# Residual LoRA gated MLP, then residual per-sequence channel mixing

A Trainium2 kernel in raw Bass, and a series of changes to it. Each change is traced through the code, then its result is given.

The kernel handles 16 tiles of 128 rows, four sequences of 32 channels each: a SiLU-gated MLP with per-sequence LoRA, then a per-sequence 32 × 32 channel mix, each added to its input. Sync loads the weights in 18 pieces through the ring `landing`, and GpSimd gathers the adapter and mix rows. ScalarE writes a float32r high part of each MLP and LoRA operand, VectorE subtracts it to get the low part, and TensorE forms the high-high, high-low and low-high products; the kernel uses eight PSUM banks. Tile 0 is unrolled with the weight splits between its steps, and tiles 1 to 15 run in one loop per engine (sync's starts at 2), in which the down-LoRA, mix and output of tile t - 1 are finished during tile t. Counting semaphores order the engines, most raised once per tile or once per section.

## The reference

~~~python
import numpy as np
import jax
import jax.numpy as jnp
def _softmax(x, axis=-1):
    return jax.nn.softmax(x, axis=axis)
def _gelu(x):
    return jax.nn.gelu(x, approximate=True)
def _silu(x):
    return jax.nn.silu(x)
def _sigmoid(x):
    return jax.nn.sigmoid(x)
def _layernorm(x, axis=-1, eps=1e-05):
    m = jnp.mean(x, axis=axis, keepdims=True)
    v = jnp.var(x, axis=axis, keepdims=True)
    return (x - m) / jnp.sqrt(v + eps)
def _scatter_add(tgt, idx, src, axis=0):
    return tgt.at[idx].add(src)
def _segment_sum(src, seg, n):
    return jax.ops.segment_sum(src, seg, n)
kernel_name = 'mk_cond_resid_d2_seqx_r8_4ebedf'
def setup_inputs(seed: int=0):
    np.random.seed(seed)
    _w = jnp.asarray
    def _rec_inputs():
        import jax
        import jax.numpy as jnp
        _rk = jax.random.key(seed)
        x = 7.22e-05 + 1 * jax.random.normal(jax.random.fold_in(_rk, 1), (64, 32, 512), jnp.float32)
        _lenS = 32 - jax.random.randint(jax.random.fold_in(_rk, 7), (64,), 0, max(1, 32 // 4) + 1, jnp.int32)
        _lenS2 = 32 - jax.random.randint(jax.random.fold_in(_rk, 8), (64,), 0, max(1, 32 // 4) + 1, jnp.int32)
        itok_B_2_6 = jax.random.randint(jax.random.fold_in(_rk, 11), (64,), 2, 7, jnp.int32)
        itok_B_0_15 = jax.random.randint(jax.random.fold_in(_rk, 12), (64,), 0, 16, jnp.int32)
        return (x, itok_B_2_6, itok_B_0_15)
    x, itok_B_2_6, itok_B_0_15 = _rec_inputs()
    def _L0_cond_setup():
        import jax, jax.numpy as jnp
        import numpy as np
        B, N, H, F = (4, 64, 512, 1376)
        L, R, RANK = (1, 16, 16)
        SCALE = 0.5
        key = jax.random.key(seed)
        ks = jax.random.split(key, 12)
        nrm = lambda k, shape, fan: jax.random.normal(k, shape, jnp.float32) * fan ** (-0.5)
        inp = {'x': jax.random.normal(ks[0], (B, N, H), jnp.float32), 'W_gate': nrm(ks[1], (F, H), H), 'W_up': nrm(ks[2], (F, H), H), 'W_down': nrm(ks[3], (H, F), F), 'A_gate': nrm(ks[4], (L, R, RANK, H), H), 'B_gate': nrm(ks[5], (L, R, F, RANK), RANK), 'A_up': nrm(ks[6], (L, R, RANK, H), H), 'B_up': nrm(ks[7], (L, R, F, RANK), RANK), 'A_down': nrm(ks[8], (L, R, RANK, F), F), 'B_down': nrm(ks[9], (L, R, H, RANK), RANK), 'lora_indices': jax.random.randint(ks[10], (B,), 0, R), 'layer_idx': 0}
        return inp
    _L0_cond_all = _L0_cond_setup()
    _L0_cond_in = {k: v for k, v in _L0_cond_all.items() if k in ('W_gate', 'W_up', 'W_down', 'A_gate', 'B_gate', 'A_up', 'B_up', 'A_down', 'B_down')}
    del _L0_cond_all
    def _L1_cond_setup():
        import jax, jax.numpy as jnp
        import numpy as np
        B, C, T = (64, 32, 512)
        S, D = (16, 32)
        key = jax.random.key(seed)
        k1, k2, k3 = jax.random.split(key, 3)
        x = jax.random.normal(k1, (B, C, T), dtype=jnp.float32)
        condition = jax.random.randint(k2, (B,), 0, S, dtype=jnp.int64)
        bound = float(np.sqrt(6.0 / C))
        weights = jax.random.uniform(k3, (S, C, D), dtype=jnp.float32, minval=-bound, maxval=bound)
        return {'x': x, 'condition': condition, 'weights': weights}
    _L1_cond_all = _L1_cond_setup()
    _L1_cond_in = {k: v for k, v in _L1_cond_all.items() if k in ('weights',)}
    del _L1_cond_all
    return {'x': x, 'itok_B_2_6': itok_B_2_6, 'itok_B_0_15': itok_B_0_15, 'L0_cond_W_gate': _L0_cond_in['W_gate'], 'L0_cond_W_up': _L0_cond_in['W_up'], 'L0_cond_W_down': _L0_cond_in['W_down'], 'L0_cond_A_gate': _L0_cond_in['A_gate'], 'L0_cond_B_gate': _L0_cond_in['B_gate'], 'L0_cond_A_up': _L0_cond_in['A_up'], 'L0_cond_B_up': _L0_cond_in['B_up'], 'L0_cond_A_down': _L0_cond_in['A_down'], 'L0_cond_B_down': _L0_cond_in['B_down'], 'L1_cond_weights': _L1_cond_in['weights']}
def reference(x, itok_B_2_6, itok_B_0_15, L0_cond_W_gate, L0_cond_W_up, L0_cond_W_down, L0_cond_A_gate, L0_cond_B_gate, L0_cond_A_up, L0_cond_B_up, L0_cond_A_down, L0_cond_B_down, L1_cond_weights):
    import jax
    import jax.numpy as jnp
    def _L0_cond_ref(x, W_gate, W_up, W_down, A_gate, B_gate, A_up, B_up, A_down, B_down, lora_indices, layer_idx):
        import jax, jax.numpy as jnp
        import numpy as np
        B, N, H, F = (4, 64, 512, 1376)
        L, R, RANK = (1, 16, 16)
        SCALE = 0.5
        def lora_add(base, inp, A, B):
            Ab = A[layer_idx][lora_indices]
            Bb = B[layer_idx][lora_indices]
            t = jnp.einsum('bri,bni->bnr', Ab, inp)
            return base + jnp.einsum('bor,bnr->bno', Bb, t) * SCALE
        gate = lora_add(jnp.einsum('bnh,fh->bnf', x, W_gate), x, A_gate, B_gate)
        up = lora_add(jnp.einsum('bnh,fh->bnf', x, W_up), x, A_up, B_up)
        act = jax.nn.silu(gate) * up
        down = lora_add(jnp.einsum('bnf,hf->bnh', act, W_down), act, A_down, B_down)
        return down
    def _L1_cond_ref(x, condition, weights):
        import jax, jax.numpy as jnp
        import numpy as np
        B, C, T = (64, 32, 512)
        S, D = (16, 32)
        W = weights[condition]
        return jnp.einsum('bct,bcd->bdt', x, W)
    x = x + _L0_cond_ref(x, L0_cond_W_gate, L0_cond_W_up, L0_cond_W_down, L0_cond_A_gate, L0_cond_B_gate, L0_cond_A_up, L0_cond_B_up, L0_cond_A_down, L0_cond_B_down, itok_B_2_6, 0)
    x = x + _L1_cond_ref(x, itok_B_0_15, L1_cond_weights)
    return x
_drawn_inputs = setup_inputs
def setup_inputs(seed=0):
    import zlib
    import numpy as np
    out = dict(_drawn_inputs(seed))
    spreads = {}
    factors = {}
    for name, (base, spread) in spreads.items():
        noise = np.random.default_rng([zlib.crc32(name.encode()), seed]).standard_normal(out[name].shape)
        drawn = base * np.exp(spread * noise) if base else spread * noise
        out[name] = jnp.asarray(drawn.astype(out[name].dtype))
    for name, factor in factors.items():
        out[name] = (out[name] * factor).astype(out[name].dtype)
    return out
~~~

## The kernel

This version passes the check below.

~~~python
from contextlib import ExitStack
import concourse.bass as bass
from concourse import mybir
F32 = mybir.dt.float32
F32R = mybir.dt.float32r
I32 = mybir.dt.int32
ALU = mybir.AluOpType
ACT = mybir.ActivationFunctionType
P = 128
SEQS, CH, H = 64, 32, 512
F = 1376
ADAPTERS, RANK = 16, 16
LORA_SCALE = 0.5
TILE_SEQS = P // CH
TILES = SEQS // TILE_SEQS
KH = H // P
RR = TILE_SEQS * RANK
SECTIONS = [(0, 512), (512, 512), (1024, F - 1024)]
NS = len(SECTIONS)
CHUNKS = [(c * P, min(P, F - c * P)) for c in range(-(-F // P))]
NC = len(CHUNKS)
A_GU = KH * 2 * RANK
A_ROW = A_GU + NC * RANK
B_ROW = 2 * F + H
WD = H + RR
HALF = WD // 2
PIECE = 1024
SLOTS = 3
def weight_pieces():
    pieces = []
    for c0, n in SECTIONS:
        for m in ("gate", "up"):
            for half in range(2):
                pieces.append((m, KH * c0 + half * 2 * n, 2 * n))
    for c in range(0, NC, 2):
        if c + 1 < NC and CHUNKS[c + 1][1] == P:
            pieces.append(("down", c, 2))
        else:
            pieces += [("down", i, 1) for i in range(c, min(c + 2, NC))]
    return pieces
PIECES = weight_pieces()
SECTION_PIECES = [4 * (s + 1) for s in range(NS)]
def section_of(chunk):
    return min(chunk // 4, NS - 1)
def build(nc, x, xT, w_gate, w_up, w_down, a_rows, b_rows, mix_rows, which, mult, lane, out):
    with ExitStack() as ctx:
        def sb(name, shape, dt=F32):
            return ctx.enter_context(nc.sbuf_tensor(name, shape, dt))
        def bank(name):
            return ctx.enter_context(nc.psum_tensor(name, [P, 512], F32))
        def sem(name):
            return ctx.enter_context(nc.semaphore(name))
        w_hi = {m: sb(f"w_{m}_hi", [P, KH * F], F32R) for m in ("gate", "up")}
        w_lo = {m: sb(f"w_{m}_lo", [P, KH * F], F32R) for m in ("gate", "up")}
        wd_hi = sb("wd_hi", [P, NC, WD], F32R)
        wd_lo = sb("wd_lo", [P, NC, WD], F32R)
        landing = sb("landing", [P, SLOTS, PIECE])
        a_raw = sb("a_raw", [P, TILE_SEQS, A_ROW])
        a_gu = sb("a_gu", [P, KH, 2, 2 * RR], F32R)
        b_raw = sb("b_raw", [RR, B_ROW])
        b_gu = sb("b_gu", [P, 2 * F], F32R)
        b_dn = sb("b_dn", [P, H], F32R)
        xT_raw = sb("xT_raw", [P, KH * P])
        xT_hi = sb("xT_hi", [P, KH * P], F32R)
        xT_lo = sb("xT_lo", [P, KH * P], F32R)
        x_sb = sb("x_sb", [P, H])
        out_sb = sb("out_sb", [P, H])
        t_mid = sb("t_mid", [P, 2 * RR])
        t_sum = sb("t_sum", [P, 2 * RR])
        t_gu = sb("t_gu", [P, 2, 2 * RR])
        t_dn = sb("t_dn", [P, 2 * RR])
        tT_hi = sb("tT_hi", [P, 2, P], F32R)
        tT_lo = sb("tT_lo", [P, 2, P], F32R)
        tdT_hi = sb("tdT_hi", [P, P], F32R)
        tdT_lo = sb("tdT_lo", [P, P], F32R)
        act = [sb(f"act{i}", [P, 512]) for i in range(2)]
        actT_hi = sb("actT_hi", [P, NC, P], F32R)
        actT_lo = sb("actT_lo", [P, NC, P], F32R)
        mix_raw = sb("mix_raw", [P, CH])
        mix_w = sb("mix_w", [P, P])
        ident = sb("ident", [P, P])
        mask = sb("mask", [P, RR])
        which_sb = sb("which_sb", [P, TILES, TILE_SEQS + 2], I32)
        mult_sb = sb("mult_sb", [P, TILE_SEQS + 2], I32)
        lane_sb = sb("lane_sb", [P, TILE_SEQS + 2], I32)
        scaled = sb("scaled", [P, TILES, TILE_SEQS + 2], I32)
        rows = sb("rows", [P, TILES, TILE_SEQS + 2], I32)
        waited = sb("waited", [1, 1], I32)
        rows_now = sb("rows_now", [P, TILE_SEQS + 1], I32)
        mix_rows_now = sb("mix_rows_now", [P, 1], I32)
        ps_gate = [bank(f"ps_gate{i}") for i in range(2)]
        ps_up = [bank(f"ps_up{i}") for i in range(2)]
        ps_down = [bank(f"ps_down{i}") for i in range(2)]
        ps_turn = bank("ps_turn")
        ps_misc = bank("ps_misc")
        w_landed = [sem(f"w_landed{i}") for i in range(SLOTS)]
        which_landed = sem("which_landed")
        xT_landed = sem("xT_landed")
        x_landed = sem("x_landed")
        a_landed = sem("a_landed")
        b_landed = sem("b_landed")
        mix_landed = sem("mix_landed")
        stored = sem("stored")
        ident_zeroed = sem("ident_zeroed")
        ident_ready = sem("ident_ready")
        mask_zeroed = sem("mask_zeroed")
        mask_ready = sem("mask_ready")
        scaled_ready = sem("scaled_ready")
        rows_ready = sem("rows_ready")
        rows_copied = sem("rows_copied")
        mix_rows_copied = sem("mix_rows_copied")
        w_hi_ready = sem("w_hi_ready")
        xT_hi_ready = sem("xT_hi_ready")
        a_gu_hi_ready = sem("a_gu_hi_ready")
        b_gu_hi_ready = sem("b_gu_hi_ready")
        a_dn_hi_ready = sem("a_dn_hi_ready")
        b_dn_hi_ready = sem("b_dn_hi_ready")
        t_mid_ready = sem("t_mid_ready")
        tT_hi_ready = sem("tT_hi_ready")
        tdT_hi_ready = sem("tdT_hi_ready")
        silu_ready = sem("silu_ready")
        actT_hi_ready = sem("actT_hi_ready")
        w_ready = sem("w_ready")
        xT_ready = sem("xT_ready")
        a_gu_ready = sem("a_gu_ready")
        b_gu_ready = sem("b_gu_ready")
        a_dn_ready = sem("a_dn_ready")
        b_dn_ready = sem("b_dn_ready")
        t_sum_ready = sem("t_sum_ready")
        t_gu_ready = sem("t_gu_ready")
        tT_ready = sem("tT_ready")
        t_dn_ready = sem("t_dn_ready")
        tdT_ready = sem("tdT_ready")
        act_ready = sem("act_ready")
        actT_ready = sem("actT_ready")
        mix_ready = sem("mix_ready")
        h_ready = sem("h_ready")
        out_ready = sem("out_ready")
        t_done = sem("t_done")
        xT_used = sem("xT_used")
        section_done = sem("section_done")
        t_turned = sem("t_turned")
        td_turned = sem("td_turned")
        act_turned = sem("act_turned")
        down_done = sem("down_done")
        down_lora_done = sem("down_lora_done")
        mix_done = sem("mix_done")
        def w_at(w, s, k):
            c0, n = SECTIONS[s]
            return w[:, KH * c0 + k * n:KH * c0 + (k + 1) * n]
        block = ctx.enter_context(nc.Block())
        @block.sync
        def _(sp):
            def load_xT(t):
                sp.dma_start(xT_raw[:, :], xT[bass.ds(t * P, P), :]).then_inc(xT_landed, 16)
            def load_x(t):
                sp.dma_start(x_sb[:, :], x[bass.ds(t * P, P), :]).then_inc(x_landed, 16)
            def store(t):
                sp.wait_ge(out_ready, t + 1)
                sp.dma_start(out[bass.ds(t * P, P), :], out_sb[:, :]).then_inc(stored, 16)
            sp.dma_start(which_sb[:, :, :], which).then_inc(which_landed, 16)
            sp.dma_start(mult_sb[:, :], mult).then_inc(which_landed, 16)
            sp.dma_start(lane_sb[:, :], lane).then_inc(which_landed, 16)
            load_xT(0)
            for n, (m, at, cols) in enumerate(PIECES):
                if n >= SLOTS:
                    sp.wait_ge(w_ready, n - SLOTS + 1)
                slot = landing[:, n % SLOTS, :]
                if m == "down":
                    k = CHUNKS[at][1]
                    sp.dma_start(slot[0:k, 0:cols * H].rearrange("p (c n) -> p c n", n=H),
                                 w_down[at * P:at * P + cols * k, :].rearrange("(c p) n -> p c n", p=k))\
                      .then_inc(w_landed[n % SLOTS], 16)
                else:
                    src = w_gate if m == "gate" else w_up
                    sp.dma_start(slot[:, 0:cols], src[:, at:at + cols]).then_inc(w_landed[n % SLOTS], 16)
            sp.wait_ge(xT_ready, 1)
            load_xT(1)
            load_x(0)
            with sp.Fori(2, TILES) as t:
                sp.wait_ge(xT_ready, t)
                load_xT(t)
                store(t - 2)
                load_x(t - 1)
            for t in (TILES - 2, TILES - 1):
                store(t)
                if t + 1 < TILES:
                    load_x(t + 1)
            sp.wait_ge(stored, 16 * TILES)
        @block.gpsimd
        def _(pool):
            pool.memset(ident[:, :], 0.0).then_inc(ident_zeroed, 1)
            pool.wait_ge(ident_zeroed, 1)
            pool.affine_select(out=ident[:, :], in_=ident[:, :], compare_op=ALU.not_equal, fill=1.0, base=0,
                               pattern=[[-1, P]], channel_multiplier=1).then_inc(ident_ready, 1)
            pool.wait_ge(rows_ready, 1)
            def indirect_after(semaphore, value):
                pool.wait_ge(semaphore, value)
                pool.tensor_tensor(waited[:, :], lane_sb[0:1, 0:1], lane_sb[0:1, 0:1], ALU.add)
            def gathers(t, first=False):
                if not first:
                    pool.wait_ge(a_dn_ready, t)
                    pool.wait_ge(b_dn_ready, t)
                now = rows[:, bass.ds(t, 1), :].rearrange("p o c -> p (o c)")
                pool.tensor_copy(rows_now[:, :], now[:, 0:TILE_SEQS + 1])\
                    .then_inc(rows_copied, 1)
                indirect_after(rows_copied, t + 1)
                for q in range(TILE_SEQS):
                    pool.indirect_dma_start(
                        a_raw[:, q, :], None, a_rows,
                        bass.IndirectOffsetOnAxis(ap=rows_now[:, q:q + 1], axis=0)).then_inc(a_landed, 16)
                pool.indirect_dma_start(
                    b_raw[:, :], None, b_rows,
                    bass.IndirectOffsetOnAxis(ap=rows_now[0:RR, TILE_SEQS:TILE_SEQS + 1], axis=0))\
                    .then_inc(b_landed, 16)
                if not first:
                    pool.wait_ge(mix_ready, t)
                pool.tensor_copy(mix_rows_now[:, :], now[:, TILE_SEQS + 1:TILE_SEQS + 2]).then_inc(mix_rows_copied, 1)
                indirect_after(mix_rows_copied, t + 1)
                pool.indirect_dma_start(
                    mix_raw[:, :], None, mix_rows,
                    bass.IndirectOffsetOnAxis(ap=mix_rows_now[:, :], axis=0))\
                    .then_inc(mix_landed, 16)
            gathers(0, first=True)
            with pool.Fori(1, TILES) as t:
                gathers(t)
        @block.scalar
        def _(sc):
            def hi(dst, src):
                return nc.scalar.activation(dst, src, ACT.Copy)
            def split_x(t, first=False):
                sc.wait_ge(xT_landed, 16 * (t + 1))
                if not first:
                    sc.wait_ge(xT_used, t)
                hi(xT_hi[:, :], xT_raw[:, :]).then_inc(xT_hi_ready, 1)
            def split_a_gu(t, first=False):
                sc.wait_ge(a_landed, 16 * TILE_SEQS * (t + 1))
                if not first:
                    sc.wait_ge(t_done, t)
                hi(a_gu[:, :, 0, :].rearrange("p k (q c) -> p q k c", q=TILE_SEQS),
                   a_raw[:, :, 0:A_GU].rearrange("p q (k c) -> p q k c", k=KH)).then_inc(a_gu_hi_ready, 1)
            def split_b_gu(t, first=False):
                sc.wait_ge(b_landed, 16 * (t + 1))
                if not first:
                    sc.wait_ge(section_done, NS * t)
                hi(b_gu[0:RR, :], b_raw[:, 0:2 * F]).then_inc(b_gu_hi_ready, 1)
            def split_weights(n0, n1):
                for n in range(n0, n1):
                    m, at, cols = PIECES[n]
                    sc.wait_ge(w_landed[n % SLOTS], 16 * (n // SLOTS + 1))
                    slot = landing[:, n % SLOTS, :]
                    if m == "down":
                        k = CHUNKS[at][1]
                        hi(wd_hi[0:k, at:at + cols, 0:H],
                           slot[0:k, 0:cols * H].rearrange("p (c n) -> p c n", n=H)).then_inc(w_hi_ready, 1)
                    else:
                        hi(w_hi[m][:, at:at + cols], slot[:, 0:cols]).then_inc(w_hi_ready, 1)
            def turn_td(t):
                sc.wait_ge(td_turned, t + 1)
                hi(tdT_hi[:, :], ps_turn[:, 0:P]).then_inc(tdT_hi_ready, 1)
            def silu(t, s):
                n = SECTIONS[s][1]
                sc.wait_ge(section_done, NS * t + s + 1)
                if s == 2:
                    sc.wait_ge(act_turned, NS * t + 1)
                nc.scalar.activation(act[s % 2][:, 0:n], ps_gate[s % 2][:, 0:n], ACT.Silu).then_inc(silu_ready, 1)
            def act_hi(t, s):
                sc.wait_ge(act_turned, NS * t + s + 1)
                for c in range(4 * s, min(4 * s + 4, NC)):
                    if CHUNKS[c][1] < P:
                        continue
                    last = c
                c0, m = 4 * s, last + 1 - 4 * s
                i = hi(actT_hi[:, c0:c0 + m, :], ps_turn[:, 0:m * P].rearrange("p (c n) -> p c n", n=P))
                if s == NS - 1:
                    k = CHUNKS[-1][1]
                    i = hi(actT_hi[0:k, NC - 1, :], ps_turn[0:k, m * P:(m + 1) * P])
                i.then_inc(actT_hi_ready, 1)
            def tile(t, first=False):
                if first:
                    split_x(t, first)
                    split_a_gu(t, first)
                    split_weights(0, SECTION_PIECES[0])
                split_b_gu(t, first)
                if not first:
                    turn_td(t - 1)
                sc.wait_ge(t_done, t + 1)
                hi(t_mid[:, :], ps_misc[:, 2 * RR:4 * RR]).then_inc(t_mid_ready, 1)
                sc.wait_ge(t_turned, t + 1)
                hi(tT_hi[:, :, :], ps_turn[:, 0:2 * P].rearrange("p (g n) -> p g n", g=2)).then_inc(tT_hi_ready, 1)
                if first:
                    split_weights(SECTION_PIECES[0], SECTION_PIECES[1])
                silu(t, 0)
                act_hi(t, 0)
                if first:
                    split_weights(SECTION_PIECES[1], SECTION_PIECES[2])
                hi(wd_hi[:, :, H:WD].rearrange("p c (q r) -> p q c r", q=TILE_SEQS),
                   a_raw[:, :, A_GU:A_ROW].rearrange("p q (c r) -> p q c r", c=NC)).then_inc(a_dn_hi_ready, 1)
                if not first:
                    sc.wait_ge(down_lora_done, t)
                hi(b_dn[0:RR, :], b_raw[:, 2 * F:B_ROW]).then_inc(b_dn_hi_ready, 1)
                silu(t, 1)
                act_hi(t, 1)
                if first:
                    split_weights(SECTION_PIECES[2], len(PIECES))
                silu(t, 2)
                act_hi(t, 2)
            def next_splits(t):
                split_x(t)
                split_a_gu(t)
            tile(0, first=True)
            with sc.Fori(1, TILES) as t:
                next_splits(t)
                tile(t)
            turn_td(TILES - 1)
        @block.vector
        def _(ve):
            def lo(dst, src, hi_part):
                return nc.vector.tensor_tensor(dst, src, hi_part.bitcast(F32), ALU.subtract)
            def split_x(t):
                ve.wait_ge(xT_hi_ready, t + 1)
                lo(xT_lo[:, :], xT_raw[:, :], xT_hi[:, :]).then_inc(xT_ready, 1)
            def split_a_gu(t):
                ve.wait_ge(a_gu_hi_ready, t + 1)
                lo(a_gu[:, :, 1, :].rearrange("p k (q c) -> p q k c", q=TILE_SEQS),
                   a_raw[:, :, 0:A_GU].rearrange("p q (k c) -> p q k c", k=KH),
                   a_gu[:, :, 0, :].rearrange("p k (q c) -> p q k c", q=TILE_SEQS)).then_inc(a_gu_ready, 1)
            def split_b_gu(t):
                ve.wait_ge(b_gu_hi_ready, t + 1)
                lo(b_gu[RR:2 * RR, :], b_raw[:, 0:2 * F], b_gu[0:RR, :]).then_inc(b_gu_ready, 1)
            def split_weights(n0, n1):
                for n in range(n0, n1):
                    m, at, cols = PIECES[n]
                    ve.wait_ge(w_hi_ready, n + 1)
                    slot = landing[:, n % SLOTS, :]
                    if m == "down":
                        k = CHUNKS[at][1]
                        lo(wd_lo[0:k, at:at + cols, 0:H], slot[0:k, 0:cols * H].rearrange("p (c n) -> p c n", n=H),
                           wd_hi[0:k, at:at + cols, 0:H]).then_inc(w_ready, 1)
                    else:
                        lo(w_lo[m][:, at:at + cols], slot[:, 0:cols], w_hi[m][:, at:at + cols]).then_inc(w_ready, 1)
            def twice(ap, lead):
                o = ap.rearrange("p (o q r) -> p o q r", o=1, q=TILE_SEQS) if lead is None else lead
                return o.to_broadcast([P, 2, TILE_SEQS, RANK])
            mask2 = twice(mask[:, :], None)
            def mask_td(t):
                ve.wait_ge(down_done, t + 1)
                nc.vector.tensor_tensor(
                    t_dn[:, :].rearrange("p (o q r) -> p o q r", o=2, q=TILE_SEQS),
                    twice(ps_down[1][:, HALF - RR:HALF], None), mask2, ALU.mult).then_inc(t_dn_ready, 1)
            def mask_t(t):
                ve.wait_ge(t_mid_ready, t + 1)
                nc.vector.tensor_tensor(t_sum[:, :], ps_misc[:, 0:2 * RR], t_mid[:, :], ALU.add)\
                    .then_inc(t_sum_ready, 1)
                ve.wait_ge(t_sum_ready, t + 1)
                by_seq = t_sum[:, :].rearrange("p (o q g r) -> p o q g r", o=1, q=TILE_SEQS, g=2)
                for g in range(2):
                    last = nc.vector.tensor_tensor(
                        t_gu[:, g, :].rearrange("p (o q r) -> p o q r", o=2, q=TILE_SEQS),
                        twice(None, by_seq[:, :, :, g, :]), mask2, ALU.mult)
                last.then_inc(t_gu_ready, 1)
            def turn_td(t):
                ve.wait_ge(tdT_hi_ready, t + 1)
                lo(tdT_lo[:, :], ps_turn[:, 0:P], tdT_hi[:, :]).then_inc(tdT_ready, 1)
            def turn_t(t):
                ve.wait_ge(tT_hi_ready, t + 1)
                lo(tT_lo[:, :, :], ps_turn[:, 0:2 * P].rearrange("p (g n) -> p g n", g=2), tT_hi[:, :, :])\
                    .then_inc(tT_ready, 1)
            def spread_mix(t):
                ve.wait_ge(mix_landed, 16 * (t + 1))
                for q in range(TILE_SEQS):
                    r = slice(q * CH, (q + 1) * CH)
                    last = nc.vector.tensor_copy(mix_w[r, r], mix_raw[r, :])
                last.then_inc(mix_ready, 1)
            def residual_h(t):
                ve.wait_ge(x_landed, 16 * (t + 1))
                ve.wait_ge(down_lora_done, t + 1)
                nc.vector.tensor_tensor(x_sb[:, 0:HALF], x_sb[:, 0:HALF], ps_down[0][:, 0:HALF], ALU.add)
                nc.vector.tensor_tensor(x_sb[:, HALF:H], x_sb[:, HALF:H], ps_down[1][:, 0:H - HALF], ALU.add)\
                    .then_inc(h_ready, 1)
            def residual_out(t, first=False):
                ve.wait_ge(mix_done, t + 1)
                if not first:
                    ve.wait_ge(stored, 16 * t)
                nc.vector.tensor_tensor(out_sb[:, :], x_sb[:, :], ps_misc[:, 0:H], ALU.add).then_inc(out_ready, 1)
            def gating(t, s):
                n = SECTIONS[s][1]
                ve.wait_ge(silu_ready, NS * t + s + 1)
                nc.vector.tensor_tensor(act[s % 2][:, 0:n], act[s % 2][:, 0:n], ps_up[s % 2][:, 0:n], ALU.mult)\
                    .then_inc(act_ready, 1)
            def act_lo(t, s):
                ve.wait_ge(actT_hi_ready, NS * t + s + 1)
                c0 = 4 * s
                m = sum(n == P for _, n in CHUNKS[c0:c0 + 4])
                i = lo(actT_lo[:, c0:c0 + m, :], ps_turn[:, 0:m * P].rearrange("p (c n) -> p c n", n=P),
                       actT_hi[:, c0:c0 + m, :])
                if s == NS - 1:
                    k = CHUNKS[-1][1]
                    i = lo(actT_lo[0:k, NC - 1, :], ps_turn[0:k, m * P:(m + 1) * P], actT_hi[0:k, NC - 1, :])
                i.then_inc(actT_ready, 1)
            def tile(t, first=False):
                split_x(t)
                split_a_gu(t)
                if first:
                    split_weights(0, SECTION_PIECES[0])
                split_b_gu(t)
                if not first:
                    mask_td(t - 1)
                mask_t(t)
                if not first:
                    turn_td(t - 1)
                turn_t(t)
                if not first:
                    spread_mix(t - 1)
                    residual_h(t - 1)
                if first:
                    split_weights(SECTION_PIECES[0], SECTION_PIECES[1])
                gating(t, 0)
                act_lo(t, 0)
                if first:
                    split_weights(SECTION_PIECES[1], SECTION_PIECES[2])
                ve.wait_ge(a_dn_hi_ready, t + 1)
                lo(wd_lo[:, :, H:WD].rearrange("p c (q r) -> p q c r", q=TILE_SEQS),
                   a_raw[:, :, A_GU:A_ROW].rearrange("p q (c r) -> p q c r", c=NC),
                   wd_hi[:, :, H:WD].rearrange("p c (q r) -> p q c r", q=TILE_SEQS)).then_inc(a_dn_ready, 1)
                ve.wait_ge(b_dn_hi_ready, t + 1)
                lo(b_dn[RR:2 * RR, :], b_raw[:, 2 * F:B_ROW], b_dn[0:RR, :]).then_inc(b_dn_ready, 1)
                gating(t, 1)
                if not first:
                    residual_out(t - 1, first=isinstance(t, int))
                act_lo(t, 1)
                if first:
                    split_weights(SECTION_PIECES[2], len(PIECES))
                gating(t, 2)
                act_lo(t, 2)
            nc.vector.memset(mix_w[:, :], 0.0).then_inc(mask_zeroed, 1)
            nc.vector.memset(mask[:, :], 0.0).then_inc(mask_zeroed, 1)
            ve.wait_ge(mask_zeroed, 2)
            for q in range(TILE_SEQS):
                last = nc.vector.memset(mask[q * CH:(q + 1) * CH, q * RANK:(q + 1) * RANK], LORA_SCALE)
            last.then_inc(mask_ready, 1)
            ve.wait_ge(which_landed, 48)
            each = [P, TILES, TILE_SEQS + 2]
            nc.vector.tensor_tensor(scaled[:, :, :], which_sb[:, :, :],
                                    mult_sb[:, :].rearrange("p (o c) -> p o c", o=1).to_broadcast(each),
                                    ALU.mult).then_inc(scaled_ready, 1)
            ve.wait_ge(scaled_ready, 1)
            nc.vector.tensor_tensor(rows[:, :, :], scaled[:, :, :],
                                    lane_sb[:, :].rearrange("p (o c) -> p o c", o=1).to_broadcast(each),
                                    ALU.add).then_inc(rows_ready, 1)
            ve.wait_ge(mask_ready, 1)
            tile(0, first=True)
            with ve.Fori(1, TILES) as t:
                tile(t)
            mask_td(TILES - 1)
            turn_td(TILES - 1)
            spread_mix(TILES - 1)
            residual_h(TILES - 1)
            residual_out(TILES - 1)
        @block.tensor
        def _(pe):
            def base(ps, m, s):
                n = SECTIONS[s][1]
                for k in range(KH):
                    x_hi, x_lo = xT_hi[:, k * P:(k + 1) * P], xT_lo[:, k * P:(k + 1) * P]
                    pe.matmul(ps[:, 0:n], x_hi, w_at(w_hi[m], s, k), start=(k == 0), stop=False)
                    pe.matmul(ps[:, 0:n], x_hi, w_at(w_lo[m], s, k), start=False, stop=False)
                    last = pe.matmul(ps[:, 0:n], x_lo, w_at(w_hi[m], s, k), start=False, stop=False)
                return last
            def lora(ps, g, s):
                c0, n = SECTIONS[s]
                b = b_gu[:, g * F + c0:g * F + c0 + n]
                pe.matmul(ps[:, 0:n], tT_hi[:, g, :], b, start=False, stop=False)
                return pe.matmul(ps[:, 0:n], tT_lo[:, g, :], b, start=False, stop=True)
            def low_rank(t, first=False):
                pe.wait_ge(xT_ready, t + 1)
                pe.wait_ge(a_gu_ready, t + 1)
                if not first:
                    pe.wait_ge(act_ready, NS * t)
                for k in range(KH):
                    x_hi, x_lo = xT_hi[:, k * P:(k + 1) * P], xT_lo[:, k * P:(k + 1) * P]
                    pe.matmul(ps_misc[:, 0:4 * RR], x_hi, a_gu[:, k, :, :].rearrange("p s c -> p (s c)"),
                              start=(k == 0), stop=(k == KH - 1), skip_group_check=True)
                    last = pe.matmul(ps_misc[:, 0:2 * RR], x_lo, a_gu[:, k, 0, :], start=False,
                                     stop=(k == KH - 1), skip_group_check=True)
                last.then_inc(t_done, 1)
            def turn_act(t, s):
                pe.wait_ge(act_ready, NS * t + s + 1)
                if s == 0:
                    pe.wait_ge(tT_ready, t + 1)
                else:
                    pe.wait_ge(actT_ready, NS * t + s)
                for i, (c0, n) in enumerate(CHUNKS[4 * s:4 * s + 4]):
                    at = c0 - SECTIONS[s][0]
                    last = pe.transpose(ps_turn[0:n, i * P:(i + 1) * P], act[s % 2][:, at:at + n], ident[:, :])
                last.then_inc(act_turned, 1)
            def down_chunks(t, c0, c1):
                for c in range(c0, c1):
                    if c == c0 or c % 4 == 0:
                        pe.wait_ge(actT_ready, NS * t + section_of(c) + 1)
                    k = CHUNKS[c][1]
                    for a, w, go in ((actT_hi, wd_hi, c == 0), (actT_hi, wd_lo, False), (actT_lo, wd_hi, False)):
                        for half in range(2):
                            last = pe.matmul(ps_down[half][:, 0:HALF], a[0:k, c, :],
                                             w[0:k, c, half * HALF:(half + 1) * HALF],
                                             start=go, stop=(c == NC - 1 and a is actT_lo))
                return last
            def turn_td(t):
                pe.wait_ge(t_dn_ready, t + 1)
                pe.wait_ge(actT_ready, NS * (t + 1))
                pe.transpose(ps_turn[:, 0:P], t_dn[:, :], ident[:, :]).then_inc(td_turned, 1)
            def down_lora(t):
                pe.wait_ge(tdT_ready, t + 1)
                for td in (tdT_hi, tdT_lo):
                    stop = td is tdT_lo
                    pe.matmul(ps_down[0][:, 0:HALF], td[:, :], b_dn[:, 0:HALF], start=False, stop=stop,
                              skip_group_check=True)
                    last = pe.matmul(ps_down[1][:, 0:H - HALF], td[:, :], b_dn[:, HALF:H], start=False, stop=stop,
                                     skip_group_check=True)
                last.then_inc(down_lora_done, 1)
            def mix(t):
                pe.wait_ge(mix_ready, t + 1)
                pe.wait_ge(h_ready, t + 1)
                pe.matmul(ps_misc[:, 0:H], mix_w[:, :], x_sb[:, :], start=True, stop=True).then_inc(mix_done, 1)
            def tile(t, first=False):
                low_rank(t, first)
                if first:
                    pe.wait_ge(w_ready, SECTION_PIECES[0])
                base(ps_gate[0], "gate", 0)
                if not first:
                    turn_td(t - 1)
                base(ps_up[0], "up", 0)
                pe.wait_ge(t_gu_ready, t + 1)
                if not first:
                    pe.wait_ge(tdT_ready, t)
                for g in range(2):
                    last = pe.transpose(ps_turn[:, g * P:(g + 1) * P], t_gu[:, g, :], ident[:, :])
                last.then_inc(t_turned, 1)
                if not first:
                    down_lora(t - 1)
                if first:
                    pe.wait_ge(w_ready, SECTION_PIECES[1])
                base(ps_gate[1], "gate", 1)
                pe.wait_ge(b_gu_ready, t + 1)
                pe.wait_ge(tT_ready, t + 1)
                lora(ps_gate[0], 0, 0)
                lora(ps_up[0], 1, 0).then_inc(section_done, 1)
                if not first:
                    mix(t - 1)
                base(ps_up[1], "up", 1)
                turn_act(t, 0)
                lora(ps_gate[1], 0, 1)
                lora(ps_up[1], 1, 1).then_inc(section_done, 1)
                if first:
                    pe.wait_ge(w_ready, SECTION_PIECES[2])
                base(ps_gate[0], "gate", 2)
                turn_act(t, 1)
                base(ps_up[0], "up", 2).then_inc(xT_used, 1)
                lora(ps_gate[0], 0, 2)
                lora(ps_up[0], 1, 2).then_inc(section_done, 1)
                if first:
                    pe.wait_ge(w_ready, len(PIECES))
                pe.wait_ge(a_dn_ready, t + 1)
                down_chunks(t, 0, 8)
                turn_act(t, 2)
                down_chunks(t, 8, NC).then_inc(down_done, 1)
            pe.wait_ge(ident_ready, 1)
            tile(0, first=True)
            with pe.Fori(1, TILES) as t:
                tile(t)
            turn_td(TILES - 1)
            down_lora(TILES - 1)
            mix(TILES - 1)
def kernel(x, itok_B_2_6, itok_B_0_15, L0_cond_W_gate, L0_cond_W_up, L0_cond_W_down, L0_cond_A_gate,
           L0_cond_B_gate, L0_cond_A_up, L0_cond_B_up, L0_cond_A_down, L0_cond_B_down, L1_cond_weights):
    import numpy as np
    import concourse.bacc as bacc
    from concourse.bass_utils import run_bass_kernel_spmd
    x = np.asarray(x)
    rows = x.reshape(SEQS * CH, H)
    def by_section(w):
        w = np.asarray(w).T.reshape(KH, P, F)
        return np.concatenate([w[:, :, c:c + n].transpose(1, 0, 2).reshape(P, KH * n) for c, n in SECTIONS], axis=1)
    def a_by_feature(a):
        return np.asarray(a)[0].reshape(ADAPTERS, RANK, KH, P).transpose(0, 3, 2, 1)
    a_down = np.asarray(L0_cond_A_down)[0]
    a_down_padded = np.zeros((ADAPTERS, RANK, NC * P), a_down.dtype)
    a_down_padded[:, :, :F] = a_down
    a_rows = np.concatenate([
        np.stack([a_by_feature(L0_cond_A_gate), a_by_feature(L0_cond_A_up)], axis=3).reshape(ADAPTERS * P, A_GU),
        a_down_padded.reshape(ADAPTERS, RANK, NC, P).transpose(0, 3, 2, 1).reshape(ADAPTERS * P, NC * RANK),
    ], axis=1)
    b_rows = np.concatenate([
        np.asarray(b)[0].transpose(0, 2, 1).reshape(ADAPTERS * RANK, -1)
        for b in (L0_cond_B_gate, L0_cond_B_up, L0_cond_B_down)], axis=1)
    adapter = np.asarray(itok_B_2_6).astype(np.int32, copy=False).reshape(TILES, TILE_SEQS)
    cond = np.asarray(itok_B_0_15).astype(np.int32, copy=False).reshape(TILES, TILE_SEQS)
    which = np.concatenate([
        np.broadcast_to(adapter, (P, TILES, TILE_SEQS)),
        np.tile(adapter.repeat(RANK, axis=1).T, (P // RR, 1))[:, :, None],
        cond.repeat(CH, axis=1).T[:, :, None],
    ], axis=2)
    p = np.arange(P, dtype=np.int32)
    mult = np.tile(np.array([P] * TILE_SEQS + [RANK, CH], np.int32), (P, 1))
    lane = np.stack([p] * TILE_SEQS + [p % RANK, p % CH], axis=1)
    arrays = {
        "x": rows,
        "xT": rows.reshape(TILES, P, KH, P).transpose(0, 3, 2, 1).reshape(TILES * P, KH * P),
        "w_gate": by_section(L0_cond_W_gate),
        "w_up": by_section(L0_cond_W_up),
        "w_down": np.asarray(L0_cond_W_down).T,
        "a_rows": a_rows,
        "b_rows": b_rows,
        "mix_rows": np.asarray(L1_cond_weights).reshape(ADAPTERS * CH, CH),
        "which": which,
        "mult": mult,
        "lane": lane,
    }
    nc = bacc.Bacc("TRN2", target_bir_lowering=False, num_devices=1, dynamic_dma_scratch_size=4096)
    arrays = {f"in_{k}": np.ascontiguousarray(v) for k, v in arrays.items()}
    args = [nc.dram_tensor(k, v.shape, mybir.dt.from_np(v.dtype), kind="ExternalInput").ap()
            for k, v in arrays.items()]
    out = nc.dram_tensor("out", (SEQS * CH, H), F32, kind="ExternalOutput").ap()
    build(nc, *args, out)
    result = run_bass_kernel_spmd(nc, [arrays], core_ids=[0])
    return result.results[0]["out"].reshape(SEQS, CH, H)
~~~

## The check

Each version is built for the chip and then run in the instruction-level simulator with its race detector on. The run must end, and the outputs must be finite and agree with the reference within bounds. A version can fail by a data race (a PSUM bank conflict among them), a semaphore race, a deadlock, NaN or inf, wrong values, a read of memory that it has not written, or a refusal by the build. The simulator fills memory that was never written with NaN and refuses most reads of bytes that still belong to an earlier tile.

## Change 1, to the kernel above

~~~diff
--- before.py
+++ after.py
@@ -25,7 +25,7 @@
 WD = H + RR
 HALF = WD // 2
 PIECE = 1024
-SLOTS = 3
+SLOTS = 4
 def weight_pieces():
     pieces = []
     for c0, n in SECTIONS:
~~~

The change raises SLOTS from 3 to 4, so landing holds four weight pieces and w_landed has four semaphores. Two things are to be checked: whether the SBUF tensors with the larger landing still fit in a partition beside the DMA scratch, and whether each load into a landing slot waits on w_ready for the last reader of the piece that held that slot before.

With `SLOTS = 4`, `landing` takes 4 × 1024 × 4 = 16,384 bytes of each partition. The gate and up weights take 88,064, `wd_hi` and `wd_lo` 50,688, `b_raw`, `b_gu` and the two `actT` tensors 35,328, and all other tensors 33,612. That is 224,076, and `dynamic_dma_scratch_size=4096`, taken as bytes of each partition, makes it 228,172. The Trainium skill's SBUF page gives 224 KiB, or 229,376 bytes, so everything fits.

Each of the 18 pieces raises `w_ready` once, on its `lo`, and that `lo` first waits for `w_hi_ready` at `n + 1`, so the increment follows both readers of the slot. Piece n takes slot n % 4, held before by piece n - 4. `sp.wait_ge(w_ready, n - SLOTS + 1)` asks for n - 3 increments, which are pieces 0 to n - 4. Piece 17, in slot 1, waits for 14 and follows piece 13. It is the fifth load on `w_landed[1]`, and ScalarE waits there for 16 × 5 = 80. No slot is overwritten early or read before it has landed.

Verdict: it passes the check.

Result: the version passed the check.

## Change 2, to the kernel above

~~~diff
--- before.py
+++ after.py
@@ -523,11 +523,19 @@
                 pe.wait_ge(h_ready, t + 1)
                 pe.matmul(ps_misc[:, 0:H], mix_w[:, :], x_sb[:, :], start=True, stop=True).then_inc(mix_done, 1)
             def tile(t, first=False):
-                low_rank(t, first)
-                if first:
-                    pe.wait_ge(w_ready, SECTION_PIECES[0])
+                def weights(pieces):
+                    if first:
+                        pe.wait_ge(w_ready, pieces)
+                if first:
+                    pe.wait_ge(xT_ready, 1)
+                    weights(2)
+                else:
+                    low_rank(t)
                 base(ps_gate[0], "gate", 0)
-                if not first:
+                if first:
+                    low_rank(t, first)
+                    weights(4)
+                else:
                     turn_td(t - 1)
                 base(ps_up[0], "up", 0)
                 pe.wait_ge(t_gu_ready, t + 1)
~~~

In the first tile the change issues base(ps_gate[0], "gate", 0) ahead of low_rank and splits the w_ready wait into counts of 2 and 4. Two things are to be checked: whether w_ready at 2 covers every w_hi and w_lo column that this base reads, and whether low_rank in its later place still lets t_done, t_gu_ready and the weight splits advance without a cycle of waits.

`base(ps_gate[0], "gate", 0)` takes `w_at` for k = 0 to 3 with n = 512, which is columns 0 to 2047 of the gate weights. Pieces 0 and 1 are gate columns 0–1023 and 1024–2047. VectorE's `lo` of piece n waits for `w_hi_ready` at n + 1 and carries the `w_ready` increment, so a count of 2 covers the high and low parts of both. Pieces 2 and 3 are the up columns, and `weights(4)` stands before `base(ps_up[0], "up", 0)`.

In tile 0, VectorE issues `split_x`, `split_a_gu`, four pieces and `split_b_gu` before `mask_t`. ScalarE issues its four pieces and `split_b_gu` before it waits for `t_done`. Sync's weight loop waits only on `w_ready`. So `xT_ready`, `a_gu_ready` and `w_ready` up to 4 advance without any matmul, and `low_rank` is reached. Its `t_done` releases `t_mid_ready`, then `t_gu_ready`. TensorE raises `t_turned` before it waits for 8 pieces, and pieces 4 to 7 need nothing later from it. No circle closes.

Verdict: it passes the check.

Result: the version passed the check.

## Change 3, on top of change 1

~~~diff
--- before.py
+++ after.py
@@ -476,7 +476,7 @@
                 pe.wait_ge(xT_ready, t + 1)
                 pe.wait_ge(a_gu_ready, t + 1)
                 if not first:
-                    pe.wait_ge(act_ready, NS * t)
+                    pe.wait_ge(out_ready, t - 1)
                 for k in range(KH):
                     x_hi, x_lo = xT_hi[:, k * P:(k + 1) * P], xT_lo[:, k * P:(k + 1) * P]
                     pe.matmul(ps_misc[:, 0:4 * RR], x_hi, a_gu[:, k, :, :].rearrange("p s c -> p (s c)"),
@@ -526,6 +526,8 @@
                 low_rank(t, first)
                 if first:
                     pe.wait_ge(w_ready, SECTION_PIECES[0])
+                else:
+                    pe.wait_ge(act_ready, NS * t)
                 base(ps_gate[0], "gate", 0)
                 if not first:
                     turn_td(t - 1)
~~~

The change makes low_rank wait for out_ready at t - 1 and moves the wait for act_ready at NS * t to just before base(ps_gate[0], "gate", 0). Two things are to be checked: whether out_ready at t - 1 covers every earlier read of ps_misc before low_rank writes it, and whether ps_gate[0] and ps_up[0] are rewritten only after silu and gating have read them.

`ps_misc` is written by `low_rank` and `mix`. In TensorE's order the last two writers before `low_rank(t)` are `low_rank(t - 1)` and `mix(t - 2)`. The reader of the latter is `residual_out(t - 2)`, whose `out_ready` increment is number t - 1, the count awaited. The readers of the former are the `t_mid` copy and the `t_sum` addition. The addition waits for `t_mid_ready` at t, and the `t_gu_ready` increment comes after a wait for `t_sum_ready` at t. TensorE awaited that `t_gu_ready` in tile t - 1. At t = 1 the new wait is for 0, and only these two readers exist, since tile 0 issues no `mix`. Every earlier read is covered.

Section 2 of tile t - 1 is the last user of `ps_gate[0]` and `ps_up[0]`. `gating(t - 1, 2)` waits for `silu_ready` at 3t, so `silu` has read the gate bank, then reads the up bank and raises `act_ready` to 3t. The moved wait asks for `NS * t` = 3t ahead of both `base` calls, so neither bank is rewritten early.

Verdict: it passes the check.

Result: the version passed the check.

## Change 4, on top of change 3

~~~diff
--- before.py
+++ after.py
@@ -25,7 +25,7 @@
 WD = H + RR
 HALF = WD // 2
 PIECE = 1024
-SLOTS = 4
+SLOTS = 3
 def weight_pieces():
     pieces = []
     for c0, n in SECTIONS:
@@ -163,6 +163,10 @@
             sp.dma_start(lane_sb[:, :], lane).then_inc(which_landed, 16)
             load_xT(0)
             for n, (m, at, cols) in enumerate(PIECES):
+                if n == SECTION_PIECES[2]:
+                    sp.wait_ge(xT_ready, 1)
+                    load_xT(1)
+                    load_x(0)
                 if n >= SLOTS:
                     sp.wait_ge(w_ready, n - SLOTS + 1)
                 slot = landing[:, n % SLOTS, :]
~~~

The change sets SLOTS to 3 and adds a wait on xT_ready, load_xT(1) and load_x(0) to the weight loop before its first down piece. Two things are to be checked: whether the xT_landed and x_landed counts awaited by split_x and residual_h match the tile each needs, and whether every load into xT_raw and x_sb follows the last use of what it overwrites.

The weight loop now issues `load_xT(1)` and `load_x(0)` at n = 12, and the lines after that loop still issue `sp.wait_ge(xT_ready, 1)`, `load_xT(1)` and `load_x(0)`. Both loads run twice. `xT_landed` reaches 16 from tile 0, 32 from the first `load_xT(1)` and 48 from the second. `split_x(1)` waits for 16 × 2 = 32, so it does not wait for the second load. At tile 2 it waits for 48, which the duplicate supplies before `load_xT(2)` has landed, so the counts no longer match the tiles.

The waits ahead of the two copies of `load_xT(1)` are for `xT_ready` at 1, which is tile 0's `lo`, and for `w_ready`, which counts weight pieces. Nothing puts the second copy before or after ScalarE's `hi(xT_hi[:, :], xT_raw[:, :])` of tile 1, so it writes `xT_raw` unordered with that read. This is the race.

`x_sb` has the same fault: `residual_h(0)` waits for 16 of 32 and updates in place. VectorE reaches it only after `split_x(1)` has awaited `xT_hi_ready` at 2, which the racing `hi` raises, so `xT_raw` is met first.

Verdict: it fails with a data race.

Result: the version failed with a data race.

~~~text
RaceCondition: Single-core race (core 0)
READ(xT_raw) without proper synchronization with prior op WRITE(xT_raw) that updates xT_landed to 48, but this READ only waited on xT_landed >= 32. The prior op is SDMA packets on HWDGE queue of SP (qSPDynamicHW) engines 0,1,2,3,4,5,6,7,8,9,10,11,12,13,14,15 (#24 on engine 0).
Prior Instruction I-93 :  SP DMACopy wait:S[xT_ready]>=1 out=[dt.float32@xT_raw_set:[[512, 128], [1, 512]]] in=[dt.float32@in_xT_set+65536:[[512, 128], [1, 512]]] queue=qSPDynamicHW mode=Copy oob_is_err=True cce_op=AluOpType.bypass single_packet=False ant_dge_precooked=True  update:S[xT_landed]+=16
[cut]
~~~
